# A change to a kernel

A Trainium2 kernel in raw Bass. Each change is traced through the code before it is run; then its result is given, and at the end why.

## The inputs

From the reference program:

~~~python
kernel_name = 'mk_metaformer_d2_conv_nchw96_r2_c54151'
~~~

The reference program's inputs, by name, type and shape:

~~~text
x: float32 [16, 48, 64, 64]
L0_conv_dw_w: float32 [4, 48, 1, 3, 3]
L0_conv_dw_b: float32 [4, 48]
L0_conv_pw_w: float32 [4, 48, 48, 1, 1]
L0_conv_pw_b: float32 [4, 48]
L0_conv_router_w: float32 [4, 48]
L0_conv_router_b: float32 [4]
L0_ffn_W1: float32 [192, 48]
L0_ffn_b1: float32 [192]
L0_ffn_W2: float32 [48, 192]
L0_ffn_b2: float32 [48]
L1_conv_ln_w: float32 [48]
L1_conv_ln_b: float32 [48]
L1_conv_in_w: float32 [4, 192, 48]
L1_conv_conv_w: float32 [4, 96, 4]
L1_conv_conv_b: float32 [4, 96]
L1_conv_xp_w: float32 [4, 38, 96]
L1_conv_dt_w: float32 [4, 96, 6]
L1_conv_dt_b: float32 [4, 96]
L1_conv_A_log: float32 [4, 96, 16]
L1_conv_Dp: float32 [4, 96]
L1_conv_out_w: float32 [4, 48, 96]
L1_ffn_W1: float32 [192, 48]
L1_ffn_b1: float32 [192]
L1_ffn_W2: float32 [48, 192]
L1_ffn_b2: float32 [48]
~~~

## The kernel

This version passes the check below. Parts that the changes do not touch are left out, as marked.

~~~python
from contextlib import ExitStack
import numpy as np
import concourse.bass as bass
from concourse import mybir
F32 = mybir.dt.float32
F16 = mybir.dt.float16
F8 = mybir.dt.float8e5
ALU = mybir.AluOpType
ACT = mybir.ActivationFunctionType
AXX = mybir.AxisListType.X
B, C, H, W = 16, 48, 64, 64
R = 2 * C
PX = H * W
PAIRS = B // 2
CH = 512
NCH = PX // CH
# ... lines 17 to 22 stand in the diff
GB = 4
NG = GRP // GB
ST = GRP * 2
QH = H // 2
L = QH * QH
DI = 2 * C
NS = 16
KC = 4
PADL = KC - 1
DG = 128 // NS
G = DI // DG
BLK = 32
ROWG = 128 // BLK
GPB = BLK // DG
QUADS = 4
UNITS = 2 * QUADS
TRIO = 3
# ... lines 40 to 59 left out
LN_DEPTH = 2
WIN = (ROWS + 2) * HP
ARENA = 30300
WS = KC + 3
HALF = 64
SM = TAPS + 2
def program(nc, a):
# ... lines 67 to 69 left out
    def sem(name):
        return ctx.enter_context(nc.semaphore(name))
    with ctx:
        ident = sb("ident", [128, 128])
        turn_by = sb("turn_by", [R, R + 2])
        centre = turn_by[:, 0:R]
        of_image = sb("of_image", [R, 2])
        average = sb("average", [R, R])
# ... lines 78 to 86 left out
        router_b = sb("router_b", [R, E])
        rank = sb("rank", [R, E])
        eps = sb("eps", [128, 3])
        w1 = sb("w1", [R, 2, 3, 128], F8)
        w2 = sb("w2", [128, 2, 3, R], F8)
        b1q = sb("b1q", [128, 2, 2], F8)
        b2q = sb("b2q", [R, 2], F8)
        b1 = sb("b1", [128, 2, 2])
        b2 = sb("b2", [R, 2])
        ln_wb = sb("ln_wb", [R, 2])
        a_all = sb("a_all", [128, QUADS, G])
        small_all = sb("small_all", [DI, QUADS, WS])
        w_dbc = sb("w_dbc", [DI, QUADS, DI + 2 * NS])
        xp_rep = sb("xp_rep", [DI, 2, 128])
        w_in = sb("w_in", [R, QUADS, 3, DI])
        wo = sb("wo", [DI, QUADS, HALF])
        dskip = sb("dskip", [DI, QUADS, DI])
# ... lines 104 to 108 left out
        sel_small = sb("sel_small", [R, SM])
# ... lines 110 to 119 left out
        arena = sb("arena", [128, ARENA])
        top = [0]
        def cut(rows, n, dt=F32, at=None):
            if at is None:
                at = top[0]
                top[0] += n
            v = arena[0:rows, at:at + n]
            return v if dt == F32 else v.bitcast(dt)
        padded = cut(R, HP * HP).rearrange("p (h w) -> p h w", h=HP)
        pix = cut(128, GRP * R).rearrange("p (g r) -> p g r", g=GRP)
        pix2 = cut(128, GRP * R).rearrange("p (g r) -> p g r", g=GRP)
        turned = cut(128, GRP * (R + 2)).rearrange("p (g r) -> p g r", g=GRP)
        sq = cut(R, LN_DEPTH * CH).rearrange("p (b n) -> p b n", b=LN_DEPTH)
        lnv = cut(R, LN_DEPTH * CH).rearrange("p (b n) -> p b n", b=LN_DEPTH)
        rstd = cut(R, LN_DEPTH * CH).rearrange("p (b n) -> p b n", b=LN_DEPTH)
# ... lines 135 to 140 stand in the diff
        h8 = cut(128, 2 * 3 * CH // 4, F8).rearrange("p (b n) -> p b n", b=2)
# ... lines 142 to 148 stand in the diff
        b2f = cut(R, 2)
        xp_dt = cut(6, QUADS * DI).rearrange("p (q d) -> p q d", q=QUADS)
        dt_w = cut(6, QUADS * DI).rearrange("p (q d) -> p q d", q=QUADS)
        a_log = cut(128, QUADS * G).rearrange("p (q g) -> p q g", q=QUADS)
# ... lines 153 to 158 stand in the diff
        xi = two_of(cut(DI, 2 * L))
        sz = two_of(cut(DI, 2 * L))
        yz = two_of(cut(DI, 2 * L))
        bmat = two_of(cut(128, 2 * L))
# ... lines 163 to 170 left out
        gel = cut(R, CH)
        assert top[0] <= ARENA, top[0]
        win = x[:, 0:2 * WIN].rearrange("p (i h w) -> p i h w", i=2, w=HP)
        xr = x[:, 2 * WIN:2 * WIN + 2 * CH].rearrange("p (i n) -> p i n", i=2)
        pwb = x[:, 2 * WIN + 2 * CH:2 * WIN + 3 * CH]
        diag = x[:, PX - TAPS * R:PX].rearrange("p (t m) -> p t m", t=TAPS)
        assert 2 * WIN + 3 * CH <= PX - TAPS * R
        ps = ctx.enter_context(nc.psum_tensor("ps", [128, 8, 512], F32))
# ... lines 179 to 184 stand in the diff
        x_in = sem("x_in")
        out_stored = [sem(f"out_stored{j}") for j in range(NCH)]
        x_spilled = sem("x_spilled")
        x_back = sem("x_back")
# ... lines 189 to 192 left out
        taps_ps = sem("taps_ps")
# ... lines 194 to 203 left out
        dve_chain = sem("dve_chain")
        yb_ready = sem("yb_ready")
        router_lhs = sem("router_lhs")
        logits_ready = sem("logits_ready")
# ... lines 208 to 211 left out
        gelu_ready = sem("gelu_ready")
# ... lines 213 to 253 left out
        h_ready = sem("h_ready")
        pr_ready = sem("pr_ready")
        last_pr = sem("last_pr")
        y_acc = sem("y_acc")
# ... lines 258 to 269 stand in the diff
        ]
        CONST_IN = 16 * len(loads)
        LN_FIRST, LN_PAIR = 3 * NCH, 3 * NCH
        T_IN, C_COL, T_ROW, C_ROW, T_NORM, T_OUT, C_INVH, T_BACK, C_INVW = range(9)
# ... lines 274 to 294 left out
        TR = R + 2
        MID = (H // 2) * W + W // 2
        centre_ps = ps[:, 4, GB * TR:GB * TR + 2]
        logits = ps[0:R, 6, GB * (R + 2):GB * (R + 2) + E]
        D_SUMS, D_MASKED, D_VAR2, D_NORMED2 = 1, 2, 4, 6
        A_SQUARE = 1
# ... lines 301 to 307 stand in the diff
        def image(t):
            return t.rearrange("p (h w) -> p h w", w=W)
        def taps_of(window, k):
            dy, dx = divmod(k, 3)
            return window[:, dy:dy + ROWS, dx:dx + W]
        def stream_parts(first, last):
            if first:
                return ("ffn0",) * NCH + ("norm",) * NCH
            if last:
                return ("ffn1",) * NCH
            return ("ffn1",) * NCH + ("ffn0",) * NCH + ("norm",) * NCH
# ... lines 319 to 321 left out
        def is_ffn(parts, t):
            return 0 <= t < len(parts) and parts[t] != "norm"
# ... lines 324 to 329 left out
        def scan_stage(prep, first, step, conv, last, early=lambda slot, v: None):
            for slot in range(G):
                early(slot, 0)
                prep(slot, 0)
            first()
            for v in range(UNITS):
                for m in range(G):
                    if v + 1 < UNITS:
                        early(m, v + 1)
# ... lines 339 to 342 left out
            last()
# ... lines 344 to 351 left out
            return divmod(n, G)
        def settled(eng):
            eng.nop(nofuse=True)
# ... lines 355 to 363 stand in the diff
                def shifted(v):
                    q, i = divmod(v, 2)
                    if v >= 2:
                        sync.wait_ge(z_ps, 2 * (p * UNITS + v - 1))
                    for h in range(2):
                        sync.dma_start(xs[h * C:(h + 1) * C, i, PADL - h:XSW],
                                       xq[i * C:(i + 1) * C, q * L:q * L + XSW - PADL + h]).then_inc(xs_in[i], 16)
                def spread_delta(v, m):
# ... lines 372 to 374 left out
                    if m == 0:
                        sync.wait_ge(delta_out, (p * UNITS + v + 1) * 16)
                        settled(sync)
# ... lines 378 to 382 left out
                def spread_state(v, k, dst, landed, freed, count):
                    sync.wait_ge(bc_out, bc_count(p, v) * 16)
                    if v >= 2:
                        settled(sync)
                        sync.wait_ge(freed, count)
                    rows = slice(DI + k * NS, DI + (k + 1) * NS)
                    sync.dma_start(dst[:, v % 2, :],
# ... lines 390 to 395 left out
                def load_window(t):
                    i = t % 2
                    if t >= 2:
                        sync.wait_ge(taps_ps, (p + 1) * NCH + t - 1)
                        settled(sync)
                        sync.wait_ge(xm_out[i], 16 * (p * (NCH // 2) + t // 2))
                    sync.dma_start(win[:, i], a["pn"][:, t * ROWS:t * ROWS + ROWS + 2, :]).then_inc(conv_in[i], 16)
                    sync.dma_start(xr[:, i, :], a["x"][p + 1][:, t * CH:(t + 1) * CH]).then_inc(conv_in[i], 16)
                def store_mixed(t):
                    sync.wait_ge(xm_ready, (p + 1) * NCH + t + 1)
                    sync.dma_start(a["xm"][:, t * CH:(t + 1) * CH], xr[:, t % 2, :]).then_inc(xm_out[t % 2], 16)
# ... lines 407 to 425 left out
                if not last:
# ... lines 427 to 429 left out
                    sync.dma_start(a["pn"], padded).then_inc(pn_out, 16)
# ... lines 431 to 433 left out
                settled(sync)
                sync.wait_ge(pix_vec, p * VEC_PAIR + vec_before(T_NORM) + NG // 4)
                if not last:
                    settled(sync)
                    sync.wait_ge(pn_out, (p + 1) * 16)
                shifted(0)
                shifted(1)
                if not last:
# ... lines 442 to 444 left out
                if not last:
                    store_mixed(NCH - 1)
                    for i in range(2):
                        sync.wait_ge(xm_out[i], (p + 1) * 16 * (NCH // 2))
                        settled(sync)
                    sync.dma_start(x[:], a["xsp"]).then_inc(x_back, 16)
                    sync.wait_ge(mo_copied, (p + 1) * 2 * QUADS)
                    sync.dma_start(xin, a["x"][p + 2]).then_inc(x_in, 16)
                    sync.wait_ge(pix_ps, p * PS_PAIR + turned_out(NG - 1))
                    sync.dma_start(col, a["xm"]).then_inc(xm_in, 16)
                for j in range(NCH):
                    sync.wait_ge(ffn_done, p * 2 * NCH + NCH + j + 1)
                    sync.dma_start(a["out"][p][:, j * CH:(j + 1) * CH],
                                   x[:, j * CH:(j + 1) * CH]).then_inc(out_stored[j], 16)
            for p in range(0, PAIRS - 1):
                pair(p, False)
            pair(PAIRS - 1, True)
            for j in range(NCH):
# ... lines 463 to 473 stand in the diff
                pe.wait_ge(ffn_done, P * 2 * NCH + MID // CH + 1)
                pe.matmul(ps[0:R, 4, 0:2], centre, x[:, MID:MID + 2], start=True, stop=True).then_inc(centre_row, 1)
            def turn_in(P, n):
# ... lines 477 to 481 left out
                if n >= 4:
                    pe.wait_ge(pix_act, P * ACT_PAIR + act_before(T_IN) + n - 3)
                    settled(pe)
                    pe.wait_ge(ln_act, P * LN_ACT + A_SQUARE + n - 4)
                    settled(pe)
                if n == 4:
                    pe.wait_ge(centre_ready, P + 1)
                    settled(pe)
                pe.wait_ge(ffn_done, P * 2 * NCH + c + 1)
                for g in range(GB):
                    px = (c * GB + g) * 128
                    mm = pe.matmul(ps[:, 4 + n % 4, g * TR:(g + 1) * TR], x[:, px:px + 128], turn_by[:],
                                   start=True, stop=True)
                mm.then_inc(pix_ps, 1)
# ... lines 496 to 499 left out
            def stream(n0, f0, parts, ready, src, P):
                for t in range(len(parts) + 3):
                    if 0 <= t - 1 < len(parts):
                        j, n = (t - 1) % NCH, n0 + t - 1
                        pe.wait_ge(squared, n + 1)
                        if not (parts[0] == "norm" and t - 1 < LN_DEPTH):
                            pe.wait_ge(logged, n - LN_DEPTH + 1)
                        pe.matmul(ps[0:R, LN_DEPTH + j % LN_DEPTH, :], average[:], sq[:, j % LN_DEPTH, :],
                                  start=True, stop=True).then_inc(averaged, 1)
                    if t < len(parts):
                        j, n = t % NCH, n0 + t
                        ready(t)
                        if not (parts[0] == "norm" and t < LN_DEPTH):
                            pe.wait_ge(normed, n - LN_DEPTH + 1)
                        pe.matmul(ps[0:R, j % LN_DEPTH, :], centre, src[parts[t]][:, j * CH:(j + 1) * CH],
                                  start=True, stop=True).then_inc(centred, 1)
                    if is_ffn(parts, t - 2):
                        j = t - 2
                        layer = int(parts[j] == "ffn1")
                        pe.wait_ge(normed, n0 + j + 1)
                        if j == 0:
                            ready(NCH - 1)
                        if j > 0:
                            pe.wait_ge(hf_ready, f0 + j)
                        settled(pe)
                        for b in range(3):
                            mm = pe.matmul(ps[:, 4 + b, :], w1[:, layer, b, :], xq8[:, j % 2, :],
                                           start=True, stop=True)
                        mm.then_inc(fc1_ready, 1)
                    if is_ffn(parts, t - 3):
                        j = t - 3
                        layer = int(parts[j] == "ffn1")
                        pe.wait_ge(h8_ready, f0 + j + 1)
                        if j > 0:
                            pe.wait_ge(yf_ready, f0 + j)
                        settled(pe)
                        for b in range(3):
                            mm = pe.matmul(ps[0:R, 7, :], w2[:, layer, b, :],
                                           h8[:, j % 2, b * CH:(b + 1) * CH],
                                           start=(b == 0), stop=(b == 2))
                        mm.then_inc(fc2_ready, 1)
                    n = turned_in(parts, t)
                    if n == 0:
                        take_middle(P)
                    if n:
                        turn_in(P, n - 1)
# ... lines 546 to 548 left out
            def turn(src, rows_in, rows_out, ready, chunks=range(NG), banks=range(NG)):
                for c in chunks:
                    ready(c)
                    for g in range(GB):
                        mm = pe.transpose(ps[0:rows_out, banks[c], g * rows_in:(g + 1) * rows_in],
                                          src(c * GB + g), ident[0:rows_in, 0:rows_in])
                    mm.then_inc(pix_ps, 1)
            def transform(src, mat, ready, chunks=range(NG), banks=range(NG)):
                for c in chunks:
                    ready(c)
                    for g in range(GB):
                        mm = pe.matmul(ps[0:R, banks[c], g * 128:(g + 1) * 128], src(c * GB + g), mat[:],
                                       start=True, stop=True)
                    mm.then_inc(pix_ps, 1)
            def first_ready(t):
                if t == 0:
# ... lines 565 to 586 stand in the diff
                              start=True, stop=True).then_inc(pw_ps, 1)
            stream(NCH, 0, stream_parts(True, False), first_ready, {"ffn0": col, "norm": xin}, 0)
            def pair(p, last):
                pe.wait_ge(normed, p * LN_PAIR + LN_FIRST)
                if not last:
# ... lines 592 to 597 left out
                def all_evacuated(stage):
                    def ready(c):
                        if c == 0:
                            pe.wait_ge(pix_act, p * ACT_PAIR + act_before(stage))
                            settled(pe)
# ... lines 603 to 613 left out
                settled(pe)
                pe.wait_ge(pix_vec, p * VEC_PAIR + vec_before(C_INVH))
                settled(pe)
                def project_in(V, q, i, c):
                    for j in range(2):
                        mm = pe.matmul(ps[0:DI, 6 + c, :], w_in[:, q, j, :],
                                       xs[:, i, c * 512 + 2 * j:c * 512 + 2 * j + 512],
                                       start=(j == 0), stop=(j == 1))
                    mm.then_inc(xi_ps, 1)
# ... lines 623 to 633 left out
                def prep_first():
# ... lines 635 to 639 left out
                    for c in range(2):
                        pe.wait_ge(xi_ready, 2 * V + c + 1)
                        of_xi(DI, 6 + c, w_dbc[:, 0, 0:DI], 0, c).then_inc(dt_ready, 1)
# ... lines 643 to 655 left out
                def prep(slot, v):
# ... lines 657 to 673 left out
                    if slot == PE_DBC:
                        for c in range(2):
                            pe.wait_ge(sz_ready, 2 * V + c + 1)
                            of_xi(128, 6 + c, w_dbc[:, q, :], i, c).then_inc(dt_ready, 1)
# ... lines 678 to 702 left out
                def states(v, r):
# ... lines 704 to 708 left out
                    for c in range(2):
                        for b in range(TRIO):
                            mm = pe.matmul(ps[b * BLK:(b + 1) * BLK, c, :], gather[:, r, :],
                                           hs[:, (r * TRIO + b) % HSS, c * 512:(c + 1) * 512],
                                           start=False, stop=(r == GPB - 1), skip_group_check=True)
                    mm.then_inc(y_acc, 1)
                def project(q, c, bank):
                    pe.wait_ge(yz_ready, p * UNITS + 2 * q + 2)
                    for i in range(2):
                        mm = pe.matmul(ps[i * HALF:(i + 1) * HALF, bank, :], wo[:, q, :],
                                       yz[:, i, c * 512:(c + 1) * 512], start=True, stop=True,
                                       skip_group_check=True)
                    mm.then_inc(mo_ready, 1)
# ... lines 722 to 752 left out
                def conv(slot, v):
# ... lines 754 to 760 left out
                    if slot in CONV_TAPS:
# ... lines 762 to 770 left out
                        for k in CONV_TAPS[slot]:
                            mm = pe.matmul(ps[0:R, 7, :], diag[:, k, :], taps_of(win[:, v % 2], k),
                                           start=(k == 0), stop=(k == TAPS - 1), skip_group_check=True)
                        if k == TAPS - 1:
                            mm.then_inc(taps_ps, 1)
                    if slot == PE_PW:
                        pe.wait_ge(gelu_ready, (p + 1) * NCH + v + 1)
# ... lines 778 to 793 left out
                def final():
# ... lines 795 to 797 left out
                    settled(pe)
                    project(QUADS - 1, 0, 6)
                    if not last:
# ... lines 801 to 804 left out
                settled(pe)
# ... lines 806 to 810 left out
                def ready(t):
# ... lines 812 to 815 left out
                    if t == 2 * NCH:
                        pe.wait_ge(x_in, (p + 3) * 16)
                stream(p * LN_PAIR + LN_FIRST, p * 2 * NCH + NCH, stream_parts(False, last), ready,
                       {"ffn1": x, "ffn0": col, "norm": xin}, p + 1)
            for p in range(0, PAIRS - 1):
                pair(p, False)
# ... lines 822 to 832 stand in the diff
                bank = ps[:, 4 + n % 4, 0:GB * TR]
                act.activation(flat(turned)[:, c * GB * TR:(c + 1) * GB * TR], bank, ACT.Copy).then_inc(pix_act, 1)
                act.activation(pix2[:, c * GB:(c + 1) * GB, :],
                               bank.rearrange("p (g r) -> p g r", g=GB)[:, :, 0:R],
                               ACT.Square).then_inc(ln_act, 1)
            def stream(n0, f0, parts, P):
                for t in range(len(parts) + 3):
                    if 0 <= t - 1 < len(parts):
                        k, n = (t - 1) % LN_DEPTH, n0 + t - 1
                        e = int(parts[t - 1] != "norm")
                        old = not (parts[0] == "norm" and t - 1 < LN_DEPTH)
                        act.wait_ge(averaged, n + 1)
                        if old:
                            act.wait_ge(rstd_ready, n - LN_DEPTH + 1)
                        act.activation(lnv[:, k, :], ps[0:R, LN_DEPTH + k, :], ACT.Ln,
                                       bias=eps[0:R, e:e + 1]).then_inc(logged, 1)
                        act.wait_ge(logged, n + 1)
                        if old:
                            act.wait_ge(normed, n - LN_DEPTH + 1)
                        act.activation(rstd[:, k, :], lnv[:, k, :], ACT.Exp, scale=-0.5).then_inc(rstd_ready, 1)
                    if t < len(parts):
                        k, n = t % LN_DEPTH, n0 + t
                        act.wait_ge(centred, n + 1)
                        if not (parts[0] == "norm" and t < LN_DEPTH):
                            act.wait_ge(averaged, n - LN_DEPTH + 1)
                        act.activation(sq[:, k, :], ps[0:R, k, :], ACT.Square).then_inc(squared, 1)
                    if is_ffn(parts, t - 2):
                        j = t - 2
                        act.wait_ge(fc1_ready, f0 + j + 1)
                        if j >= 2:
                            act.wait_ge(hr_ready, 2 * (f0 + j - 1))
                        act.activation(hf[:, j % 2, :], ps[:, 4:7, :].rearrange("p b n -> p (b n)"),
                                       ACT.Copy).then_inc(hf_ready, 1)
                    if turned_in(parts, t):
                        turn_in(P, turned_in(parts, t) - 1)
            def router(count):
                act.wait_ge(logit_max, count)
                act.activation(rt[:, 1, :], rt[:, 0, :], ACT.Exp, bias=rs[:, 0:1]).then_inc(exps_ready, 1)
            def evac(p, stage, dst, rows, cols):
                for c in range(SIZE[stage]):
                    act.wait_ge(pix_ps, p * PS_PAIR + ps_before(stage) + c + 1)
                    act.activation(dst[:, c * cols:(c + 1) * cols], ps[0:rows, c, 0:cols],
                                   ACT.Copy).then_inc(pix_act, 1)
            def evac_turned(p, dst, done, chunks=range(NG), banks=range(NG)):
                turned = dst[:].rearrange("p (v u) -> p u v", u=W)
                for c in chunks:
                    act.wait_ge(pix_ps, p * PS_PAIR + done(c))
                    act.activation(turned[:, 2 * GB * c:2 * GB * (c + 1), :],
# ... lines 881 to 895 stand in the diff
                    act.wait_ge(pw_ps, j + 1)
                    if j >= 2:
                        act.wait_ge(xm_ready, j - 1)
# ... lines 899 to 904 stand in the diff
                act.wait_ge(ln_dve, p * LN_DVE + D_SUMS)
                act.activation(nrm[:, 1, :], nrm[:, 0, :], ACT.Ln, bias=eps[:, 0:1],
                               scale=1.0 / C).then_inc(ln_act, 1)
                act.activation(nrm[:, 3, :], nrm[:, 0, :], ACT.Ln).then_inc(ln_act, 1)
                act.wait_ge(ln_act, l0 + A_LOG_V)
                act.activation(nrm[:, 2, :], nrm[:, 1, :], ACT.Exp, scale=-0.5).then_inc(ln_act, 1)
                act.wait_ge(ln_act, l0 + A_LOG_S)
                act.activation(nrm[:, 4, :], nrm[:, 3, :], ACT.Exp, scale=0.5).then_inc(ln_act, 1)
            def rest(p, last):
# ... lines 914 to 916 left out
                if not last:
# ... lines 918 to 920 left out
                for c in range(NCR):
                    act.wait_ge(pix_ps, p * PS_PAIR + ps_before(C_ROW) + c + 1)
                    part = slice(c * 512, (c + 1) * 512)
                    act.activation(flat(xd[:])[:, part], ps[:, c, :], ACT.Copy).then_inc(pix_act, 1)
                    act.activation(flat(pix)[:, part], ps[:, c, :], ACT.Square).then_inc(ln_act, 1)
                for h in range(2):
                    part = slice(h * (ST // 2), (h + 1) * (ST // 2))
                    act.wait_ge(ln_dve, d0 + D_VAR2 + h)
                    act.activation(st[:, 2, part], st[:, 1, part], ACT.Ln, bias=eps[:, 1:2],
                                   scale=1.0 / C).then_inc(ln_act, 1)
                    act.wait_ge(ln_act, l0 + A_LOG2 + 2 * h)
                    act.activation(st[:, 3, part], st[:, 2, part], ACT.Exp, scale=-0.5).then_inc(ln_act, 1)
# ... lines 933 to 939 left out
                part = lambda t, c: t[:, c * 512:(c + 1) * 512]
                def silu_xi(v):
# ... lines 942 to 945 left out
                    for c in range(2):
                        act.wait_ge(xi_ps, 2 * V + c + 1)
                        act.activation(part(xi[:, i, :], c), ps[0:DI, 6 + c, :], ACT.Silu,
                                       bias=small_all[:, q, KC:KC + 1]).then_inc(xi_ready, 1)
# ... lines 950 to 957 left out
                def softplus(v):
# ... lines 959 to 963 left out
                    for c in range(2):
                        act.wait_ge(dt_ready, 2 * V + c + 1)
                        act.activation(part(delta, c), ps[0:DI, 6 + c, :], ACT.Softplus,
                                       bias=small_all[:, v // 2, KC + 1:KC + 2]).then_inc(delta_ready, 1)
                def first_states(c, bank, made, dst, kept):
                    act.wait_ge(made, 2 * p + c + 1)
                    act.activation(part(dst[:, 0, :], c), ps[:, bank, :], ACT.Copy).then_inc(kept, 1)
# ... lines 971 to 987 left out
                def early(slot, v):
# ... lines 989 to 1024 left out
                def decay(v, m):
# ... lines 1026 to 1029 left out
                    act.activation(da[:, m % DAS, :], dbc[:, m % DBC, :], ACT.Exp,
                                   scale=a_all[:, v // 2, m:m + 1]).then_inc(da_ready, 1)
# ... lines 1032 to 1068 left out
                def gelu(v):
                    act.preload_act_table(ACT.Gelu)
                    act.wait_ge(taps_ps, (p + 1) * NCH + v + 1)
                    if v:
                        act.wait_ge(pw_ps, (p + 1) * NCH + v)
                    act.activation(gel, ps[0:R, 7, :], ACT.Gelu,
                                   bias=sel_small[:, TAPS:TAPS + 1]).then_inc(gelu_ready, 1)
                    exp_table()
                def final():
                    if not last:
# ... lines 1079 to 1081 left out
                scan_stage(prep, first, step, lambda slot, v: None, final, early)
                evac_turned(p, xq, inverted, evens(NG // 2, NG), INV_BANK)
                evac(p, T_BACK, flat(pix), 128, GB * R)
                stream(p * LN_PAIR + LN_FIRST, p * 2 * NCH + NCH, stream_parts(False, last), p + 1)
            roots(0)
            for p in range(0, PAIRS - 2):
                rest(p, False)
                roots(p + 1)
            rest(PAIRS - 2, False)
            roots(PAIRS - 1)
# ... lines 1092 to 1114 stand in the diff
                dve.wait_ge(dve_chain, base[0] + steps[0])
            rows = lambda t: t.rearrange("p g (i c) -> p (g i) c", c=C)
            half = lambda t, h: t[:, h * (GRP // 2):(h + 1) * (GRP // 2), :]
            half_st = lambda k, h: st[:, k, h * (ST // 2):(h + 1) * (ST // 2)]
# ... lines 1119 to 1121 left out
            def point_turn(P):
                dve.wait_ge(centre_row, P + 1)
                dve.tensor_tensor(turn_by[:, R:TR], ps[0:R, 4, 0:1].broadcast_to([R, 2]), of_image[:],
                                  ALU.mult).then_inc(cvec_ready, 1)
# ... lines 1126 to 1130 left out
            def stream(n0, f0, parts, edged, P):
                for t in range(1, len(parts) + 4):
# ... lines 1133 to 1138 left out
                    if is_ffn(parts, t - 1):
# ... lines 1140 to 1144 left out
                        dve.tensor_tensor(xq8[:, j % 2, :], ps[0:R, j % 2, :], rstd[:, j % 2, :],
                                          ALU.mult, saturate=False).then_inc(normed, 1)
                    elif t - 1 < len(parts):
# ... lines 1148 to 1152 left out
                        dve.tensor_tensor(rows, image(ps[0:R, j % LN_DEPTH, :]), image(rstd[:, j % LN_DEPTH, :]),
                                          ALU.mult).then_inc(normed, 1)
# ... lines 1155 to 1158 left out
                    if is_ffn(parts, t - 2):
# ... lines 1160 to 1164 left out
                        dve.tensor_scalar(hr[:, j % 2, 0:2 * CH], hf[:, j % 2, 0:2 * CH],
                                          b1[:, layer, 0:1], 0.0, ALU.add, ALU.max).then_inc(hr_ready, 1)
                        dve.tensor_scalar(hr[:, j % 2, 2 * CH:], hf[:, j % 2, 2 * CH:],
                                          b1[:, layer, 1:2], 0.0, ALU.add, ALU.max).then_inc(hr_ready, 1)
                    if is_ffn(parts, t - 4):
# ... lines 1170 to 1174 left out
                        dve.tensor_scalar(yb[:, j % 2, :], yf[:, j % 2, :], b2[:, layer:layer + 1], None,
                                          ALU.add).then_inc(yb_ready, 1)
                    if is_ffn(parts, t - 2):
# ... lines 1178 to 1182 left out
                        dve.tensor_copy(h8[:, j % 2, :], hr[:, j % 2, :], saturate=False).then_inc(h8_ready, 1)
# ... lines 1184 to 1190 left out
            def router_pool():
                link(dve.reduce_sum(pooled[:], chunk_sums[:], AXX))
                dve.tensor_scalar(pool_lhs[:], pool_mask[:], pooled[:, 0:1], None,
                                  ALU.mult).then_inc(router_lhs, 1)
            def router_max(count):
                dve.wait_ge(logits_ready, count)
                link(dve.tensor_tensor(rt[:, 0, :], logits, router_b[:], ALU.add))
                link(dve.reduce_max(rs[:, 1:2], rt[:, 0, :], AXX))
                dve.tensor_scalar(rs[:, 0:1], rs[:, 1:2], -1.0, None, ALU.mult).then_inc(logit_max, 1)
            def router_choose(count):
                dve.wait_ge(exps_ready, count)
                link(dve.reduce_sum(rs[:, 2:3], rt[:, 1, :], AXX))
                link(dve.reciprocal(rs[:, 3:4], rs[:, 2:3]))
                link(dve.tensor_scalar(rt[:, 2, :], rt[:, 1, :], rs[:, 3:4], None, ALU.mult))
                link(dve.reduce_max(rs[:, 4:5], rt[:, 2, :], AXX))
                link(dve.tensor_scalar(rt[:, 3, :], rt[:, 2, :], rs[:, 4:5], None, ALU.is_equal))
                link(dve.tensor_tensor(rt[:, 4, :], rt[:, 3, :], rank[:], ALU.mult))
                link(dve.reduce_max(rs[:, 5:6], rt[:, 4, :], AXX))
                link(dve.tensor_scalar(rt[:, 5, :], rt[:, 4, :], rs[:, 5:6], None, ALU.is_equal))
                link(dve.tensor_scalar(rs[:, 6:7], rs[:, 4:5], 1e-8, None, ALU.add))
                link(dve.reciprocal(rs[:, 7:8], rs[:, 6:7]))
                link(dve.tensor_tensor(rs[:, 3:4], rs[:, 4:5], rs[:, 7:8], ALU.mult))
                for tab, out in ((tab_small, sel_small), (tab_pw, sel_pw)):
                    link(dve.tensor_scalar(out[:], tab[:, 0, :], rt[:, 5, 0:1], None, ALU.mult))
                    for e in range(1, E):
                        link(dve.scalar_tensor_tensor(out=out[:], in0=tab[:, e, :], scalar=rt[:, 5, e:e + 1],
                                                      in1=out[:], op0=ALU.mult, op1=ALU.add))
                dve.tensor_scalar(pw_gated[:], sel_pw[:], rs[:, 3:4], None, ALU.mult)
                dve.tensor_scalar(pw_bias[:], sel_small[:, TAPS + 1:TAPS + 2], rs[:, 3:4], None, ALU.mult)
                dve.tensor_tensor(diag, ident[0:R, 0:R].rearrange("p (o m) -> p o m", o=1)
# ... lines 1221 to 1230 stand in the diff
                turned = dst[:].rearrange("p (v u) -> p u v", u=W)
                for c in chunks:
                    dve.wait_ge(pix_ps, p * PS_PAIR + done(c))
# ... lines 1234 to 1240 stand in the diff
                by_image = lambda t: t.rearrange("p (g i) -> p g i", i=2)
                def scale(src, k, h):
                    by_row = lambda t: half(t, h).rearrange("p g (i c) -> p g i c", c=C)
                    dve.tensor_tensor(by_row(pix), by_row(src),
                                      half_st(k, h).rearrange("p (g i o) -> p g i o", i=2, o=1)
                                      .broadcast_to([128, GRP // 2, 2, C]), ALU.mult).then_inc(ln_dve, 1)
                sum_squares(p, NG - 1).then_inc(ln_dve, 1)
                if not last:
                    router_pool()
                dve.wait_ge(ln_act, a0 + A_RSTD)
                link(dve.tensor_tensor(by_image(st[:, 0, :]), turned[:, :, R:TR], by_image(nrm[:, 2, 0:ST]),
                                       ALU.mult))
                link(dve.tensor_tensor(by_image(st[:, 1, :]), by_image(st[:, 0, :]),
                                       of_centre(nrm[:, 2, ST:ST + 2]), ALU.mult))
                dve.wait_ge(ln_act, a0 + A_ROOT)
                link(dve.tensor_tensor(nrm[:, 5, :], nrm[:, 2, :], nrm[:, 4, :], ALU.mult))
                link(dve.tensor_tensor(by_image(st[:, 5, :]), by_image(nrm[:, 5, 0:ST]),
                                       of_centre(nrm[:, 5, ST:ST + 2]), ALU.mult))
                link(dve.tensor_scalar(st[:, 6, :], st[:, 5, :], 1e-6, 0.7, ALU.add, ALU.mult))
                link(dve.tensor_tensor(st[:, 5, :], st[:, 1, :], st[:, 6, :], ALU.is_ge))
                link(dve.tensor_tensor(st[:, 7, :], st[:, 5, :], nrm[:, 2, 0:ST], ALU.mult))
                scale(turned[:, :, 0:R], 7, 0)
                if not last:
# ... lines 1264 to 1266 left out
                if not last:
# ... lines 1268 to 1276 left out
                for c in odds(0, NG):
                    dve.wait_ge(pix_ps, p * PS_PAIR + ps_before(T_NORM) + c + 1)
                    w0 = 2 * GB * c
                    dve.tensor_scalar(xq4[:, w0 // QH, w0 % QH:w0 % QH + 2 * GB],
                                      ps[0:R, c, :].rearrange("p (w a h) -> p w a h", a=2, h=QH),
# ... lines 1282 to 1288 stand in the diff
                    dve.tensor_tensor(u[:, 0, :], delta, xi[:, 0, :], ALU.mult).then_inc(u_ready, 1)
                def add_back(chunks):
                    for c in chunks:
                        dve.wait_ge(pix_ps, p * PS_PAIR + turned_out(c))
                        part = xd[:, c * GB:(c + 1) * GB, :].rearrange("p g (i c) -> p g i c", i=2)
                        back = ps[:, TURN_BANK[c], :].rearrange("p (g i c) -> p g i c", i=2, c=HALF)
                        dve.tensor_tensor(part, part, back[:, :, :, 0:C], ALU.add).then_inc(pix_dve, 1)
                def step(v, m):
# ... lines 1297 to 1304 left out
                    dve.tensor_tensor(driven, driven, bmat[:, v % 2, :], ALU.mult).then_inc(bu_ready, 1)
# ... lines 1306 to 1309 left out
                    dve.tensor_tensor_scan(hs[:, m % HSS, :], da[:, m % DAS, :], driven, 0.0,
                                           ALU.mult, ALU.add).then_inc(h_ready, 1)
                    if v == UNITS - 1 and m in DVE_TURN:
                        add_back(DVE_TURN[m])
                def final():
# ... lines 1315 to 1318 left out
                    dve.tensor_tensor(hs[:, slot, :], hs[:, slot, :], cmat[:, i, :],
                                      ALU.mult).then_inc(last_pr, 1)
# ... lines 1321 to 1323 left out
                    dve.tensor_tensor(yz[:, i, :], two(0, DI), sz[:, i, :], ALU.mult).then_inc(yz_ready, 1)
# ... lines 1325 to 1331 left out
                if not last:
                    dve.wait_ge(x_back, (p + 1) * 16)
                for c in range(NG):
                    dve.wait_ge(pix_ps, p * PS_PAIR + ps_before(C_INVW) + c + 1)
                    part = x[:, c * 512:(c + 1) * 512]
                    dve.tensor_tensor(part, part, ps[0:R, c, :], ALU.add).then_inc(pix_dve, 1)
                stream(p * LN_PAIR + LN_FIRST, p * 2 * NCH + NCH, stream_parts(False, last), 2 * (p + 2), p + 1)
                assert last or steps[0] == CHAIN, steps
            linked = both_norms(0, False)
            for p in range(0, PAIRS - 2):
                rest(p, False, linked)
                both_norms(p + 1, False)
            rest(PAIRS - 2, False, linked)
            linked = both_norms(PAIRS - 1, True)
# ... lines 1346 to 1352 stand in the diff
                pool.memset(padded[:, 1:1 + H, 0:HP:HP - 1], 0.0).then_inc(borders, 1)
            def ffn(layer, f0, stored):
                for j in range(NCH):
# ... lines 1356 to 1358 left out
                    part = slice(j * CH, (j + 1) * CH)
                    pool.tensor_tensor(x[:, part], (x if layer else col)[:, part], yb[:, j % 2, :],
                                       ALU.add).then_inc(ffn_done, 1)
            edges()
            for j in range(NCH):
                pool.wait_ge(pwb_ready, j + 1)
                part = slice(j * CH, (j + 1) * CH)
                pool.tensor_tensor(col[:, part], xin[:, part], pwb0[:, j % 2, :], ALU.add).then_inc(xm_ready, 1)
            ffn(0, 0, None)
            def pair(p, last):
                pool.wait_ge(pix_act, p * ACT_PAIR + act_before(T_NORM) + NG // 4)
                settled(pool)
                pool.wait_ge(pix_vec, p * VEC_PAIR + vec_before(T_NORM) + NG // 4)
                if not last:
                    settled(pool)
                    pool.wait_ge(pn_out, (p + 1) * 16)
                settled(pool)
                pool.memset(xs[:, :, 0:PADL], 0.0).then_inc(xs_zero, 1)
                def prep(slot, v):
                    V = p * UNITS + v
                    i = v % 2
                    if slot == POOL_U and v:
# ... lines 1381 to 1383 left out
                        pool.tensor_tensor(u[:, i, :], delta, xi[:, i, :], ALU.mult).then_inc(u_ready, 1)
                def step(v, m):
# ... lines 1386 to 1391 left out
                    if v < UNITS - 1 or m < G - 1:
                        pool.wait_ge(h_ready, n + 1)
                        product = hs[:, m % HSS, :]
                        pool.tensor_tensor(product, product, cmat[:, v % 2, :],
                                           ALU.mult).then_inc(pr_ready, 1)
                    if m == POOL_GATE and v:
                        gate(v - 1)
                def gate(v):
                    V = p * UNITS + v
                    pool.wait_ge(y_copied, p * (UNITS - 1) + v + 1)
                    pool.tensor_tensor(yz[:, v % 2, :], yz[:, v % 2, :], sz[:, v % 2, :],
                                       ALU.mult).then_inc(yz_ready, 1)
                def mix(t):
# ... lines 1405 to 1407 left out
                    pool.tensor_tensor(xr[:, i, :], xr[:, i, :], pwb, ALU.add).then_inc(xm_ready, 1)
# ... lines 1409 to 1429 left out
def constants():
# ... lines 1431 to 1444 left out
    return {
# ... lines 1446 to 1454 left out
        "rank": np.tile(np.arange(E, 0, -1, dtype=np.float32), (R, 1)),
        "eps": np.tile(np.array([1e-6, 1e-5, 1.0], np.float32), (128, 1)),
    }
def layouts(v):
# ... lines 1459 to 1473 left out
    o["router_b"] = np.tile(f["L0_conv_router_b"], (R, 1))
    w1 = np.zeros((R, 2, 3, 128), np.float32)
    w2 = np.zeros((128, 2, 3, R), np.float32)
    b1 = np.zeros((128, 2, 2), np.float32)
    b2 = np.zeros((R, 2), np.float32)
# ... lines 1479 to 1496 left out
    rank = xp.shape[1] - 2 * NS
# ... lines 1498 to 1512 left out
    steps = [b * GPB + r for r in range(GPB) for b in range(TRIO)]
# ... lines 1514 to 1531 left out
~~~

## The check

Each version is built for the chip and then run in the instruction-level simulator with its race detector on. The run must end, and the outputs must be finite and agree with the reference within bounds. A version can fail by a data race, a semaphore race, a deadlock, NaN or inf, wrong values, a read of memory that it has not written, or a refusal by the build. The simulator fills memory that was never written with NaN and refuses most reads of bytes that still belong to an earlier tile. The race detector takes semaphore waits and drains, with what follows from them, as order. Queue order serves between TensorE's matmuls and transposes, except in the row-tile case below; on another engine it does not order a compute instruction's write after an earlier compute instruction's read, whatever the distance. It also counts as data races, when nothing orders them, two engines on one PSUM bank and 32-partition quadrant, reads included; two matmuls from different row tiles of one tiling mode into one bank and quadrant; and two Pool instructions in which different Q7 cores both read or both write the same 16 partitions, the cores being counted from each operand's start partition. A wait on an engine's compute instruction covers its earlier compute instructions. Most reads of SBUF or PSUM bytes last written under another tensor's name are refused, padding included.

## Change 1, to the kernel above

~~~diff
--- before.py
+++ after.py
@@ -17,6 +17,8 @@
 ROWS = CH // W
 E = 4
 TAPS = 9
+PE_TAPS = 4
+WARM_EARLY = 16
 HP = H + 2
 HID = 4 * C
 GRP = 32
@@ -135,6 +137,7 @@
         gel0 = cut(R, 2 * CH).rearrange("p (b n) -> p b n", b=2)
         pwb0 = cut(R, 2 * CH).rearrange("p (b n) -> p b n", b=2)
         xin = cut(R, PX)
+        gel0_end = top[0]
         xq8 = cut(R, 2 * CH // 4, F8).rearrange("p (b n) -> p b n", b=2)
         hf = cut(128, 2 * 3 * CH // 2, F16).rearrange("p (b n) -> p b n", b=2)
         hr = cut(128, 2 * 3 * CH // 2, F16).rearrange("p (b n) -> p b n", b=2)
@@ -142,7 +145,8 @@
         yf = cut(R, 2 * CH // 2, F16).rearrange("p (b n) -> p b n", b=2)
         yb = cut(R, 2 * CH // 2, F16).rearrange("p (b n) -> p b n", b=2)
         assert top[0] <= ARENA
-        top[0] = 0
+        setup_at = gel0_end
+        top[0] = setup_at
         w1f = cut(R, 2 * 3 * 128).rearrange("p (l b m) -> p l b m", l=2, b=3)
         w2f = cut(128, 2 * 3 * R).rearrange("p (l b m) -> p l b m", l=2, b=3)
         b1f = cut(128, 4).rearrange("p (l b) -> p l b", l=2)
@@ -153,6 +157,7 @@
         a_exp = cut(128, QUADS * G).rearrange("p (q g) -> p q g", q=QUADS)
         wi_raw = cut(R, QUADS * 3 * DI).rearrange("p (q j d) -> p q j d", q=QUADS, j=3)
         cw = cut(R, QUADS * 3 * DI).rearrange("p (q j d) -> p q j d", q=QUADS, j=3)
+        assert top[0] <= ARENA, top[0]
         top[0] = 0
         two_of = lambda t: t.rearrange("p (i n) -> p i n", i=2)
         xs = cut(R, 2 * XSW).rearrange("p (i n) -> p i n", i=2)
@@ -179,6 +184,9 @@
         def two(b, rows=128):
             return ps[0:rows, b:b + 2, :].rearrange("p b n -> p (b n)")
         const_in = sem("const_in")
+        early_in = sem("early_in")
+        first_x = [sem(f"first_x{j}") for j in range(3)]
+        conv_sum = sem("conv_sum")
         setup_dve = sem("setup_dve")
         setup_pe = sem("setup_pe")
         setup_act = sem("setup_act")
@@ -258,12 +266,14 @@
         yz_ready = sem("yz_ready")
         y_copied = sem("y_copied")
         mo_ready = sem("mo_ready")
+        early = [(centre, "centre"), (average[:], "average"), (eps[:], "eps")]
+        EARLY_IN = 16 * len(early)
         loads = [
-            (ident[:], "ident"), (centre, "centre"), (of_image[:], "of_image"), (average[:], "average"),
+            (ident[:], "ident"), (of_image[:], "of_image"),
             (pool_mask[:], "pool_mask"), (dct_t[:], "dct_t"), (dct_i[:], "dct_i"),
             (sel_centre[:], "sel_centre"), (spread[:], "spread"), (gather[:], "gather"),
             (tab_small[:], "tab_small"), (tab_pw[:], "tab_pw"), (router_w[:], "router_w"),
-            (router_b[:], "router_b"), (rank[:], "rank"), (eps[:], "eps"), (w1f, "w1"),
+            (router_b[:], "router_b"), (rank[:], "rank"), (w1f, "w1"),
             (w2f, "w2"), (b1f, "b1"), (b2f, "b2"), (ln_wb[:], "ln_wb"), (xp_dt, "xp_dt"),
             (dt_w, "dt_w"), (a_log, "a_log"), (small_all[:], "small"),
             (w_dbc[:, :, DI:], "xp_bc"), (xp_rep[:], "xp_rep"), (wi_raw, "wi_raw"), (cw, "conv_bc"), (wo[:], "wo"),
@@ -301,7 +311,7 @@
         A_LOG_V, A_LOG_S, A_RSTD, A_ROOT = range(NG + 1, NG + 5)
         A_SQUARE2, A_LOG2 = NG + 5, NG + 5 + NCR
         LN_DVE, LN_ACT = 7, A_LOG2 + 3
-        PROLOGUE, CHAIN = 24, 30
+        PROLOGUE, CHAIN = 24 + 1 + NCH * (TAPS - PE_TAPS), 30
         XSL = 16 * 2
         def flat(t):
             return t.rearrange("p g r -> p (g r)")
@@ -355,9 +365,13 @@
         block = ctx.enter_context(nc.Block())
         @block.sync
         def _(sync):
+            for dst, name in early:
+                sync.dma_start(dst, a[name]).then_inc(early_in, 16)
+            for j in range(4):
+                part = slice(j * 2 * CH, (j + 1) * 2 * CH)
+                sync.dma_start(xin[:, part], a["x"][0][:, part]).then_inc(first_x[j] if j < 3 else x_in, 16)
             for dst, name in loads:
                 sync.dma_start(dst, a[name]).then_inc(const_in, 16)
-            sync.dma_start(xin, a["x"][0]).then_inc(x_in, 16)
             sync.wait_ge(xm_ready, NCH)
             sync.dma_start(xin, a["x"][1]).then_inc(x_in, 16)
             def pair(p, last):
@@ -463,11 +477,9 @@
                 sync.wait_ge(out_stored[j], 16 * PAIRS)
         @block.tensor
         def _(pe):
-            pe.wait_ge(const_in, CONST_IN)
-            for q in range(QUADS):
-                mm = pe.matmul(ps[0:DI, q, 0:DI], xp_dt[:, q, :], dt_w[:, q, :], start=True, stop=True)
-            mm.then_inc(setup_pe, 1)
-            pe.wait_ge(setup_dve, 1)
+            pe.wait_ge(early_in, EARLY_IN)
+            for _ in range(WARM_EARLY):
+                pe.matmul(ps[R:128, 7, 0:R], average[:, 0:128 - R], average[:], start=True, stop=True)
             def take_middle(P):
                 pe.wait_ge(hf_ready, P * 2 * NCH + NCH)
                 settled(pe)
@@ -565,22 +577,32 @@
                     pe.wait_ge(xm_ready, NCH)
                 if t == NCH:
                     pe.wait_ge(x_in, 32)
-            pe.wait_ge(x_in, 16)
-            stream(0, 0, ("norm",) * NCH, lambda t: None, {"norm": xin}, None)
+            def part_ready(t):
+                if t % 2 == 0:
+                    pe.wait_ge(first_x[t // 2] if t < 6 else x_in, 16)
+            stream(0, 0, ("norm",) * NCH, part_ready, {"norm": xin}, None)
             router(1)
+            pe.wait_ge(const_in, CONST_IN)
+            for q in range(QUADS):
+                mm = pe.matmul(ps[0:DI, 7, q * DI:(q + 1) * DI], xp_dt[:, q, :], dt_w[:, q, :],
+                               start=True, stop=True)
+            mm.then_inc(setup_pe, 1)
             pe.wait_ge(expert_ready, 1)
+            settled(pe)
             for t in range(NCH + 1):
                 if t < NCH:
                     if t >= 4:
-                        pe.wait_ge(gelu_ready, t - 3)
-                    for k in range(TAPS):
+                        pe.wait_ge(conv_sum, t - 3)
+                    for k in range(PE_TAPS):
                         mm = pe.matmul(ps[0:R, t % 4, :], diag[:, k, :],
                                        taps_of(padded[:, t * ROWS:t * ROWS + ROWS + 2, :], k),
-                                       start=(k == 0), stop=(k == TAPS - 1))
+                                       start=(k == 0), stop=(k == PE_TAPS - 1))
                     mm.then_inc(taps_ps, 1)
                 if t >= 1:
                     j = t - 1
                     pe.wait_ge(gelu_ready, j + 1)
+                    if j == 3:
+                        pe.wait_ge(setup_dve, 1)
                     if j >= 4:
                         pe.wait_ge(pwb_ready, j - 3)
                     pe.matmul(ps[0:R, 4 + j % 4, :], pw_gated[:], gel0[:, j % 2, :],
@@ -822,11 +844,9 @@
             pair(PAIRS - 1, True)
         @block.scalar
         def _(act):
-            act.wait_ge(const_in, CONST_IN)
+            act.wait_ge(early_in, EARLY_IN)
             exp_table = lambda: act.preload_act_table_set("natural_log_exp_and_others")
             exp_table()
-            act.activation(a_exp, a_log, ACT.Exp).then_inc(setup_act, 1)
-            act.wait_ge(setup_dve, 1)
             def turn_in(P, n):
                 c = IN_ORDER[n]
                 act.wait_ge(pix_ps, P * PS_PAIR + ps_before(T_IN) + n + 1)
@@ -881,15 +901,17 @@
                                    ps[0:R, banks[c], :].rearrange("p (u v) -> p u v", v=W),
                                    ACT.Copy).then_inc(pix_act, 1)
             stream(0, 0, ("norm",) * NCH, None)
+            act.wait_ge(const_in, CONST_IN)
+            act.activation(a_exp, a_log, ACT.Exp).then_inc(setup_act, 1)
             router(1)
             act.preload_act_table(ACT.Gelu)
             act.wait_ge(expert_ready, 1)
             for t in range(NCH + 1):
                 if t < NCH:
-                    act.wait_ge(taps_ps, t + 1)
+                    act.wait_ge(conv_sum, t + 1)
                     if t >= 2:
                         act.wait_ge(pw_ps, t - 1)
-                    act.activation(gel0[:, t % 2, :], ps[0:R, t % 4, :], ACT.Gelu,
+                    act.activation(gel0[:, t % 2, :], sq[:, t % 2, :], ACT.Gelu,
                                    bias=sel_small[:, TAPS:TAPS + 1]).then_inc(gelu_ready, 1)
                 if t >= 1:
                     j = t - 1
@@ -899,6 +921,7 @@
                     act.activation(pwb0[:, j % 2, :], ps[0:R, 4 + j % 4, :], ACT.Identity,
                                    bias=pw_bias[:, 0:1]).then_inc(pwb_ready, 1)
             exp_table()
+            act.wait_ge(setup_dve, 1)
             stream(NCH, 0, stream_parts(True, False), 0)
             def roots(p):
                 l0 = p * LN_ACT
@@ -1092,23 +1115,7 @@
             rest(PAIRS - 1, True)
         @block.vector
         def _(dve):
-            dve.wait_ge(const_in, CONST_IN)
-            for f, r in ((w1f, w1[:]), (w2f, w2[:]), (b1f, b1q[:]), (b2f, b2q[:])):
-                last = dve.tensor_copy(r, f, saturate=False)
-            last.then_inc(dve_chain, 1)
-            dve.wait_ge(dve_chain, 1)
-            dve.tensor_copy(b1[:], b1q[:])
-            dve.tensor_copy(b2[:], b2q[:])
-            dve.wait_ge(setup_act, 1)
-            dve.tensor_scalar(a_all[:], a_exp, -1.0, None, ALU.mult)
-            dve.tensor_tensor(w_in[:], wi_raw, cw, ALU.mult)
-            for q in range(QUADS):
-                dve.tensor_scalar(dskip[:, q, :], ident[0:DI, 0:DI], small_all[:, q, KC + 2:KC + 3], None,
-                                  ALU.mult)
-            dve.wait_ge(setup_pe, 1)
-            dve.tensor_copy(w_dbc[:, :, 0:DI], ps[0:DI, 0:QUADS, 0:DI]).then_inc(setup_dve, 1)
-            dve.wait_ge(setup_dve, 1)
-            base, steps = [1], [0]
+            base, steps = [0], [0]
             def link(ins):
                 steps[0] += 1
                 ins.then_inc(dve_chain, 1)
@@ -1221,10 +1228,41 @@
                                   .broadcast_to([R, TAPS, R]),
                                   sel_small[:, 0:TAPS].rearrange("p (t o) -> p t o", o=1)
                                   .broadcast_to([R, TAPS, R]), ALU.mult).then_inc(expert_ready, 1)
+            def setup():
+                for f, r in ((w1f, w1[:]), (w2f, w2[:]), (b1f, b1q[:])):
+                    dve.tensor_copy(r, f, saturate=False)
+                link(dve.tensor_copy(b2q[:], b2f, saturate=False))
+                dve.tensor_copy(b1[:], b1q[:])
+                dve.tensor_copy(b2[:], b2q[:])
+                dve.wait_ge(setup_act, 1)
+                dve.tensor_scalar(a_all[:], a_exp, -1.0, None, ALU.mult)
+                dve.tensor_tensor(w_in[:], wi_raw, cw, ALU.mult)
+                for q in range(QUADS):
+                    dve.tensor_scalar(dskip[:, q, :], ident[0:DI, 0:DI], small_all[:, q, KC + 2:KC + 3], None,
+                                      ALU.mult)
+                dve.wait_ge(setup_pe, 1)
+                dve.tensor_copy(w_dbc[:, :, 0:DI], ps[0:DI, 7, 0:QUADS * DI].rearrange("p (q d) -> p q d", q=QUADS)).then_inc(setup_dve, 1)
+            def conv_taps(t):
+                if t >= 2:
+                    dve.wait_ge(gelu_ready, t - 1)
+                part = sq[:, t % 2, :]
+                shifted = lambda k: taps_of(padded[:, t * ROWS:t * ROWS + ROWS + 2, :], k)
+                link(dve.tensor_scalar(image(part), shifted(PE_TAPS), sel_small[:, PE_TAPS:PE_TAPS + 1], None,
+                                       ALU.mult))
+                for k in range(PE_TAPS + 1, TAPS):
+                    link(dve.scalar_tensor_tensor(out=image(part), in0=shifted(k), scalar=sel_small[:, k:k + 1],
+                                                  in1=image(part), op0=ALU.mult, op1=ALU.add))
+                dve.wait_ge(taps_ps, t + 1)
+                dve.tensor_tensor(part, part, ps[0:R, t % 4, :], ALU.add).then_inc(conv_sum, 1)
             stream(0, 0, ("norm",) * NCH, 2, None)
+            dve.wait_ge(const_in, CONST_IN)
             router_pool()
             router_max(1)
             router_choose(1)
+            conv_taps(0)
+            setup()
+            for t in range(1, NCH):
+                conv_taps(t)
             stream(NCH, 0, stream_parts(True, False), 2, 0)
             assert steps[0] == PROLOGUE, steps
             def evac_turned(p, dst, done, chunks, banks=range(NG)):
@@ -1234,7 +1272,7 @@
                     dve.tensor_copy(turned[:, 2 * GB * c:2 * GB * (c + 1), :],
                                     ps[0:R, banks[c], :].rearrange("p (u v) -> p u v", v=W)).then_inc(pix_vec, 1)
             def both_norms(p, last):
-                base[0], steps[0] = p * CHAIN + 1 + PROLOGUE, 0
+                base[0], steps[0] = p * CHAIN + PROLOGUE, 0
                 a0 = p * LN_ACT
                 spread_c = lambda t: t.rearrange("p (s o) -> p s o", o=1).broadcast_to([128, t.shape[1], C])
                 of_centre = lambda t: t.rearrange("p (o i) -> p o i", o=1).broadcast_to([128, GRP, 2])
@@ -1282,7 +1320,7 @@
                                       ln_wb[:, 0:1], ln_wb[:, 1:2], ALU.mult, ALU.add).then_inc(pix_vec, 1)
                 return steps[0]
             def rest(p, last, linked):
-                base[0], steps[0] = p * CHAIN + 1 + PROLOGUE, linked
+                base[0], steps[0] = p * CHAIN + PROLOGUE, linked
                 def first():
                     V = p * UNITS
                     dve.wait_ge(delta_ready, 2 * V + 2)
@@ -1346,7 +1384,6 @@
             rest(PAIRS - 1, True, linked)
         @block.gpsimd
         def _(pool):
-            pool.wait_ge(setup_dve, 1)
             def edges():
                 settled(pool)
                 pool.memset(padded[:, 0:HP:HP - 1, :], 0.0).then_inc(borders, 1)
~~~

### Trace

1. Hunks, in order.
 - Constants PE_TAPS=4 and WARM_EARLY=16.
 - The setup staging (`w1f` … `cw`) moves from arena offset 0 to `gel0_end`, with an assert.
 - New semaphores `early_in`, `first_x[0..2]`, `conv_sum`.
 - `centre`, `average`, `eps` leave `loads` for `early`. PROLOGUE becomes 24+1+8*5=65.
 - Sync loads early constants, then x in four parts, then the rest.
 - PE: warm matmuls into bank 7 partitions 96:128; `part_ready`; setup matmuls moved after the router into bank 7; four taps in PE; `conv_sum` and `setup_dve` waits.
 - ACT: `a_exp` moved, gelu reads `sq`, `setup_dve` wait moved.
 - DVE: setup moved into `setup()`, new `conv_taps`, bases lowered by 1.
 - Pool: the `setup_dve` wait removed.

2. Space. padded 4356, pix and pix2 3072 each, turned 32*98=3136, sq/lnv/rstd 1024 each, gel0/pwb0 1024 each, xin 4096: `gel0_end`=22852 words. Setup: 768+576+4+2+384+384+48+48+1152+1152=4518, end 27370. ARENA is 30300, so 2930 words (11720 bytes) remain. The assert holds.

3. Does staging now collide with live data? Below 22852 nothing overlaps, so Pool's `memset` of padded and the x load at time zero touch other bytes. Above, it shares bytes with xq8 (22852–23108), hf (to 24644), hr (to 26180), h8 and yf. DVE writes xq8 over `w1f`: the `w1f`, `w2f`, `b1f`, `b2f` reads are covered by `link(dve.tensor_copy(b2q[:], b2f...))`, whose wait covers earlier DVE work. The `a_exp`, `wi_raw`, `cw` reads are covered by the links of `conv_taps(1)`. ACT writes hf after `act.wait_ge(setup_dve, 1)`, and DVE had waited `setup_pe` and `setup_act` before that increment, so PE's reads of `xp_dt`/`dt_w` and ACT's of `a_log` are inside it.

4. x loading. Parts of 1024 columns signal first_x0, 1, 2 and x_in. `part_ready` waits at t=0, 2, 4, 6; chunk t=7 lies in part 3, waited at t=6. Each semaphore has one DMA in flight. The next x_in DMA follows `xm_ready >= NCH`, which descends from PE's waits, so 32 at t==NCH is unambiguous. Pool's read of `xin` follows `pwb_ready`, which follows PE as well.

5. Early constants. The first stream uses centre and average in PE and eps in ACT; both engines wait `early_in` 48 = 3*16. The shown DVE norm operation reads PSUM and rstd only; its neighbours 1148–1152 and 1155–1158 are left out. DVE waits const_in before `router_pool`. PE's router matmul precedes PE's own const_in wait. Could `router_w` be missing? Its printed lines are left out, but the operand `pool_lhs` comes from DVE after const_in through `router_lhs`, which carries the order if waited as the name shows.

6. Warm matmuls: lhsT `average[:,0:32]` is [96,32], rhs [96,96], output ps[96:128,7,0:96]. M=32 and N=96 match. The Trainium skill's TensorE page allows column tile starts at 0/32/64/96. Contraction starts at partition 0, as in the ordinary matmuls, so no second row tile arises. No other engine touches bank 7 then.

7. Setup matmuls: columns q*96 up to 384, within the 512 of one bank; each is start/stop alone, so clearing bits, which leaves data, costs nothing (the PSUM page). All four use rows 0:6, one row tile. DVE reads bank 7 after `setup_pe`. The next bank 7 writer is pw with j=3, bank 4+3, behind `if j == 3: pe.wait_ge(setup_dve, 1)`. The view "p (q d)" gives [96,4,96], matching `w_dbc[:, :, 0:DI]`.

8. DVE chain count. Router: 1+2+11+8=22; the passing 24 leaves one link per stream, and CHAIN 30 = 22+7+1 agrees. New: setup one, conv_taps 1 plus k=5..8, five each, 40. 24+1+40=65. The old separate first increment (base 1) is gone, and bases are 0 and p*CHAIN+PROLOGUE. Counts agree.

9. conv_taps operands. `image(part)` [96,8,64] against the window [96,8,64]; scalars [96,1]; all SBUF starts at partition 0. The final add has one PSUM operand. Taps 0–3 in PE and 4–8 in DVE sum to nine. RAW on part closes by each link's wait; sel_small was linked; padded by DVE's earlier links and the border wait inside the stream (its line left out, argument `2` retained).

10. sq slots. conv_taps(0) writes sq[0], last read by PE for chunk 6; averaged → ACT → rstd → DVE's norm. That is ordered. t=2 writes sq[0]: waits gelu_ready 1, chunk 0 consumed. t=7 waits gelu_ready 6, chunk 5, same slot. Then the second stream's ACT Square writes sq[0] after ACT's own gelu read; queue order would not serve. `centred >= 9` comes from PE after it waited gelu_ready 8 at j=7, which covers both slots.

11. Conv PSUM banks t%4. t=0..3 write banks 0–3 after expert_ready, with stream reads by ACT and DVE behind it. t=4 waits conv_sum 1, DVE's read of chunk 0; t=7 waits 4, chunk 3. ACT no longer reads them. Second stream bank 3: gelu_ready 8 implies conv_sum 8.

12. Deadlock. DVE: conv_taps(0) needs taps_ps 1, which PE gives after const_in, setup_pe and expert_ready. setup() needs setup_act, given by ACT before its router. t=2 needs gelu_ready 1: ACT needs conv_sum 1 only. ACT t=2 needs conv_sum 3 and pw_ps 1; PE gives pw_ps 1 after gelu_ready 1. PE t=4 needs conv_sum 1; j=3 needs gelu_ready 4 and setup_dve, already set by DVE before chunk 1. ACT j=2 needs xm_ready 1 from Pool, no longer blocked. No cycle. t=7, j=7 run the same way.

13. Later users of the setup products: PE's w1, w_in, w_dbc follow setup_dve, ACT's a_all follows its wait, DVE's b1/b2 follow later links. The Exp for `a_exp` runs before the Gelu preload, under the ln/exp set. taps_ps and gelu_ready still rise 8 in the prologue, so the pair offsets hold. The name `early` in sync's scope is the program's list as far as printed.

14. Weighing. No fault was found. The riskiest new access is the reuse of `sq` by DVE and then by ACT's second stream; PE's `pe.wait_ge(gelu_ready, j + 1)` at j=7 closes it through `centred`. The bank 7 setup read is closed by the j == 3 wait. What stays open is in omitted lines. The forecast is that the check should pass.

Verdict before the run: it passes the check (chance of passing: 83 in 100).

### Result

The version passed the check. It also gave the right result on a Trainium2 chip.

## Why change 1 passed

A near version failed with a data race:

~~~text
PsumBankConflict: PSUM bank conflict (core 0): DVE READ(ps) and the earlier PE WRITE(ps) both use PSUM bank 6, partitions 0-31, and nothing orders them: the earlier instruction is PE instruction #36 and engine DVE is only synchronized with PE instructions through #33.
Prior Instruction I-3022 :  PE Matmult out=[dt.float32@ps_set+3072:[[4096, 96], [1, 96]]] in=[dt.float32@arena_set+24778:[[30300, 6], [1, 96]], dt.float32@arena_set+24394:[[30300, 6], [1, 96]]] start_tensor_calc=True stop_tensor_calc=True tile_size=(32, 128) tile_position=(0, 0) 
[cut]
~~~

From that version to this one:

~~~diff
--- before.py
+++ after.py
@@ -585,5 +585,6 @@
             pe.wait_ge(const_in, CONST_IN)
             for q in range(QUADS):
-                mm = pe.matmul(ps[0:DI, 4 + q, 0:DI], xp_dt[:, q, :], dt_w[:, q, :], start=True, stop=True)
+                mm = pe.matmul(ps[0:DI, 7, q * DI:(q + 1) * DI], xp_dt[:, q, :], dt_w[:, q, :],
+                               start=True, stop=True)
             mm.then_inc(setup_pe, 1)
             pe.wait_ge(expert_ready, 1)
@@ -601,5 +602,5 @@
                     j = t - 1
                     pe.wait_ge(gelu_ready, j + 1)
-                    if j == 0:
+                    if j == 3:
                         pe.wait_ge(setup_dve, 1)
                     if j >= 4:
@@ -1241,5 +1242,5 @@
                                       ALU.mult)
                 dve.wait_ge(setup_pe, 1)
-                dve.tensor_copy(w_dbc[:, :, 0:DI], ps[0:DI, 4:4 + QUADS, 0:DI]).then_inc(setup_dve, 1)
+                dve.tensor_copy(w_dbc[:, :, 0:DI], ps[0:DI, 7, 0:QUADS * DI].rearrange("p (q d) -> p q d", q=QUADS)).then_inc(setup_dve, 1)
             def conv_taps(t):
                 if t >= 2:
~~~

The easiest break is the place of the four setup matmuls. PE issues them right after `router(1)`. DVE meanwhile may still be in `router_max(1)`, reading `logits`, which is `ps[0:R, 6, ...]`, bank 6. This version sends all four to bank 7: `ps[0:DI, 7, q * DI:(q + 1) * DI]`, columns 0 to 384. DVE reads bank 7 only after `dve.wait_ge(setup_pe, 1)`, and PE's next bank 7 writer waits at `if j == 3: pe.wait_ge(setup_dve, 1)`.

The near version wrote `ps[0:DI, 4 + q, 0:DI]`, so q = 2 hit bank 6. The message agrees: `ps_set+3072` is 6*512, and the operands at 24394 and 24778 are `xp_dt` and `dt_w` for q = 2. PE #36 would be three after #33, likely the router matmul that DVE had waited for: 16 warm, 16 stream and one router matmul make 33. The DVE read is likely the `logits` operand; the message prints no DVE line. Disjoint columns (0:96 against 392:396) do not help. The message and the PSUM page both go by bank and 32-partition quadrant. Later writers of bank 6 follow `pe.wait_ge(expert_ready, 1)`, after DVE's router work.

The trace in hindsight. The forecast was right. Step 7 decided it: it closes bank 7 by `setup_pe` and the j == 3 wait. It never sets the early setup matmuls against DVE's bank 6 `logits` read, the hazard that the choice of bank 7 avoids, so the reasons are incomplete. The recount gives 22852, 4518, 27370 and 65, and the message's 24394 and 24778 confirm the arena offsets. Step 8's "one link per stream" and CHAIN's extra 1 are inferred from left-out lines. Step 5 rests on the left-out router matmul, and steps 5 and 9 on left-out stream lines. The pass settles those doubts for the simulator, and the correct chip result is consistent with them.

To carry over. When setup matmuls move behind other PE work, list every PSUM bank that another engine may still be reading at that point, small results parked in spare columns included, and find the wait that orders each shared bank and quadrant.
